# Two conditioned transformer blocks with self-attention, cross-attention and feed-forward layers

A Trainium2 kernel in Tile, and a series of changes to it. Each change is traced through the code, then its result is given.

Six phases (self-attention, cross-attention and feed-forward for each of two layers) run over every batch, and each pair of phase and batch is a job of 8 attention units or 4 feed-forward units. The main loop software-pipelines units: iteration i emits `stage_t` for unit i, `stage_s` for a unit `LEAD_S` ahead, `stage_a` for one further ahead, and then `stage_o` or `ffn_hidden` for unit i. The next job's `prepare` is called in the middle of a job, and `finish` of a job is emitted at the end of the next job's first iteration, or after the loop for the last job. TensorE writes PSUM tiles of the tags `m`, `s` and `t`, VectorE and ScalarE drain them into SBUF tiles, most of them in rotating tags, and GpSimd does SBUF-only elementwise work. Dependencies on tiles and the slot count of each tag order everything; no semaphore is written by hand.

## The inputs

The reference program's inputs, by name, type and shape:

~~~text
x: float32 [16, 256, 256]
cond_1024: float32 [16, 256]
ctx_768: float32 [16, 256, 192]
L0_xcond_ln1_w: float32 [256]
L0_xcond_ln1_b: float32 [256]
L0_xcond_g1_w: float32 [256, 256]
L0_xcond_g1_b: float32 [256]
L0_xcond_b1_w: float32 [256, 256]
L0_xcond_b1_b: float32 [256]
L0_xcond_ln2_w: float32 [256]
L0_xcond_ln2_b: float32 [256]
L0_xcond_g2_w: float32 [256, 256]
L0_xcond_g2_b: float32 [256]
L0_xcond_b2_w: float32 [256, 256]
L0_xcond_b2_b: float32 [256]
L0_xcond_sa_wq: float32 [256, 1024]
L0_xcond_sa_wkv: float32 [256, 2048]
L0_xcond_sa_wo: float32 [1024, 256]
L0_xcond_sa_bo: float32 [256]
L0_xcond_ca_lnc_w: float32 [192]
L0_xcond_ca_lnc_b: float32 [192]
L0_xcond_ca_wq: float32 [256, 1024]
L0_xcond_ca_wkv: float32 [192, 2048]
L0_xcond_ca_wo: float32 [1024, 256]
L0_xcond_ca_bo: float32 [256]
L0_xcond_ff_w1: float32 [256, 1024]
L0_xcond_ff_b1: float32 [1024]
L0_xcond_ff_w2: float32 [1024, 256]
L0_xcond_ff_b2: float32 [256]
L1_xcond_ln1_w: float32 [256]
L1_xcond_ln1_b: float32 [256]
L1_xcond_ln2_w: float32 [256]
L1_xcond_ln2_b: float32 [256]
L1_xcond_ln3_w: float32 [256]
L1_xcond_ln3_b: float32 [256]
L1_xcond_Wqkv: float32 [256, 768]
L1_xcond_bqkv: float32 [768]
L1_xcond_Wos: float32 [256, 256]
L1_xcond_bos: float32 [256]
L1_xcond_Wq: float32 [256, 256]
L1_xcond_bq: float32 [256]
L1_xcond_Wk: float32 [192, 256]
L1_xcond_bk: float32 [256]
L1_xcond_Wv: float32 [192, 256]
L1_xcond_bv: float32 [256]
L1_xcond_Woc: float32 [256, 256]
L1_xcond_boc: float32 [256]
L1_xcond_W1: float32 [256, 1024]
L1_xcond_b1: float32 [1024]
L1_xcond_W2: float32 [1024, 256]
L1_xcond_b2: float32 [256]
L1_xcond_Wmod: float32 [256, 1536]
L1_xcond_bmod: float32 [1536]
~~~

## The kernel

This version passes the check below.

~~~python
from contextlib import ExitStack
import numpy as np
import concourse.bass as bass
import concourse.tile as tile
from concourse import mybir
from concourse.masks import make_identity
from concourse._compat import with_exitstack
F32 = mybir.dt.float32
AF = mybir.ActivationFunctionType
ALU = mybir.AluOpType
AX = mybir.AxisListType
P = 128
N = 256
D = 256
DC = 192
CW = 96
H = 16
EPS = 1e-5
NT = N // P
KC = D // P
LEAD_S = 1
S_BANKS = 4
@with_exitstack
def two_blocks(ctx: ExitStack, tc: tile.TileContext, a: dict, out: bass.AP):
    nc = tc.nc
    NB = a["x"].shape[0]
    assert NB >= 2
    const = ctx.enter_context(tc.tile_pool(name="const", bufs=1))
    resid = ctx.enter_context(tc.tile_pool(name="resid", bufs=1))
    wpool = ctx.enter_context(tc.tile_pool(name="wpool", bufs=2))
    work = ctx.enter_context(tc.tile_pool(name="work", bufs=2))
    stat = ctx.enter_context(tc.tile_pool(name="stat", bufs=4))
    psum = ctx.enter_context(tc.tile_pool(name="psum", bufs=3, space=bass.MemoryType.PSUM))
    def ps(shape, name):
        return psum.tile(shape, F32, tag="m", name=name, bufs=6 - S_BANKS)
    flip = [0]
    def evacuate(dst, src):
        flip[0] ^= 1
        if flip[0]:
            nc.scalar.copy(dst, src)
        else:
            nc.vector.tensor_copy(dst, src)
    ident = const.tile([P, P], F32, name="ident")
    make_identity(nc, ident)
    swap = const.tile([P, P], F32, name="swap")
    ident_pairs = ident.rearrange("p (i two) -> p i two", two=2)
    swap_pairs = swap.rearrange("p (i two) -> p i two", two=2)
    nc.vector.tensor_copy(swap_pairs[:, :, 0:1], ident_pairs[:, :, 1:2])
    nc.vector.tensor_copy(swap_pairs[:, :, 1:2], ident_pairs[:, :, 0:1])
    neg_half = const.tile([P, NT], F32, name="neg_half")
    nc.gpsimd.memset(neg_half, -0.5)
    row_of, n_rows = {}, 0
    for name, size, width in [
        ("L0_xcond_ln1_w", D, P), ("L0_xcond_ln1_b", D, P), ("L0_xcond_g1_b", D, P), ("L0_xcond_b1_b", D, P),
        ("L0_xcond_ln2_w", D, P), ("L0_xcond_ln2_b", D, P), ("L0_xcond_g2_b", D, P), ("L0_xcond_b2_b", D, P),
        ("L0_xcond_ff_b1", 4 * D, P), ("L0_xcond_ca_lnc_w", DC, CW), ("L0_xcond_ca_lnc_b", DC, CW),
        ("L1_xcond_ln1_w", D, P), ("L1_xcond_ln1_b", D, P), ("L1_xcond_ln2_w", D, P), ("L1_xcond_ln2_b", D, P),
        ("L1_xcond_ln3_w", D, P), ("L1_xcond_ln3_b", D, P), ("L1_xcond_bmod", 6 * D, P), ("L1_xcond_b1", 4 * D, P),
    ]:
        row_of[name] = (n_rows, size // width, width)
        n_rows += size // width
    head_rows = {"q1": n_rows, "k1": n_rows + 4, "q2": n_rows + 8, "k2": n_rows + 12}
    n_rows += 16
    rows = const.tile([n_rows, P], F32, name="rows")
    nc.gpsimd.memset(rows, 0.0)
    cols = const.tile([P, n_rows], F32, name="cols")
    def load_rows():
        for name, (r, n, w) in row_of.items():
            nc.sync.dma_start(out=rows[r : r + n, 0:w], in_=a[name].rearrange("(r w) -> r w", w=w))
        for key, src in (
            ("q1", a["L1_xcond_bqkv"][0:D]), ("k1", a["L1_xcond_bqkv"][D : 2 * D]),
            ("q2", a["L1_xcond_bq"]), ("k2", a["L1_xcond_bk"]),
        ):
            r = head_rows[key]
            nc.sync.dma_start(
                out=rows[r : r + 4, :].rearrange("r (j e) -> r j e", e=32)[:, :, 0:16],
                in_=src.rearrange("(r j e) -> r j e", r=4, e=16),
            )
    def column(name, c):
        r, _, w = row_of[name]
        return cols[0:w, r + c : r + c + 1]
    cond = const.tile([NB, D], F32, name="cond")
    nc.sync.dma_start(out=cond, in_=a["cond_1024"])
    load_rows()
    rope = const.tile([P, 2, 2, N], F32, name="rope")
    sig = const.tile([NB, D], F32, name="sig")
    nc.scalar.activation(sig, cond, AF.Sigmoid)
    silu = const.tile([NB, D], F32, name="silu")
    nc.vector.tensor_mul(silu, sig, cond)
    condT = const.tile([P, 2, KC, NB], F32, name="condT")
    pc = ps([P, 2, KC, NB], "p_cond")
    for s, src in enumerate((cond, silu)):
        for c in range(KC):
            nc.tensor.transpose(pc[:, s, c, :], src[:, c * P : (c + 1) * P], ident[:NB, :NB])
    nc.vector.tensor_copy(condT, pc)
    pr = ps([P, n_rows], "p_rows")
    nc.tensor.transpose(pr, rows, ident[:n_rows, :n_rows])
    nc.vector.tensor_copy(cols, pr)
    def load_modulation(shift_w, scale_w, name):
        w = wpool.tile([P, KC, 2, D], F32, tag="mod", name=f"mod_{name}", bufs=1)
        nc.sync.dma_start(out=w[:, :, 0, :], in_=shift_w.rearrange("(c p) m -> p c m", p=P))
        nc.sync.dma_start(out=w[:, :, 1, :], in_=scale_w.rearrange("(c p) m -> p c m", p=P))
        return w
    def modulation(name, which, w, ln_w, ln_b, shift_b, scale_b):
        factor = const.tile([P, KC, NB], F32, name=f"fac_{name}")
        addend = const.tile([P, KC, NB], F32, name=f"add_{name}")
        pm = ps([P, 2, KC, NB], f"p_mod_{name}")
        for s in range(2):
            for m in range(KC):
                for k in range(KC):
                    nc.tensor.matmul(
                        pm[:, s, m, :], w[:, k, s, m * P : (m + 1) * P], condT[:, which, k, :],
                        start=(k == 0), stop=(k == KC - 1),
                    )
        for m in range(KC):
            one = stat.tile([P, NB], F32, tag="one", name=f"one_{name}_{m}")
            nc.vector.tensor_scalar(one, pm[:, 1, m, :], scale_b(m), 1.0, ALU.add, ALU.add)
            nc.vector.tensor_scalar(factor[:, m, :], one, ln_w(m), None, ALU.mult)
            nc.vector.tensor_scalar(one, one, ln_b(m), None, ALU.mult)
            nc.vector.scalar_tensor_tensor(addend[:, m, :], pm[:, 0, m, :], shift_b(m), one, ALU.add, ALU.add)
        return factor, addend
    def layer0_modulation(i):
        w = load_modulation(a[f"L0_xcond_b{i}_w"], a[f"L0_xcond_g{i}_w"], f"a{i}")
        return lambda: modulation(
            f"a{i}", 0, w,
            lambda m: column(f"L0_xcond_ln{i}_w", m), lambda m: column(f"L0_xcond_ln{i}_b", m),
            lambda m: column(f"L0_xcond_b{i}_b", m), lambda m: column(f"L0_xcond_g{i}_b", m),
        )
    def layer1_modulation(i):
        at = 2 * (i - 1) * D
        w = load_modulation(
            a["L1_xcond_Wmod"][:, at : at + D], a["L1_xcond_Wmod"][:, at + D : at + 2 * D], f"b{i}"
        )
        c = at // P
        return lambda: modulation(
            f"b{i}", 1, w,
            lambda m: column(f"L1_xcond_ln{i}_w", m), lambda m: column(f"L1_xcond_ln{i}_b", m),
            lambda m: column("L1_xcond_bmod", c + m), lambda m: column("L1_xcond_bmod", c + KC + m),
        )
    xs = []
    def load_x(b):
        t = resid.tile([P, NT, D], F32, tag=f"x{b}", name=f"x{b}")
        nc.sync.dma_start(out=t, in_=a["x"][b].rearrange("(t p) d -> p t d", p=P))
        xs.append(t)
    def chunked(src, p=P):
        return src.rearrange("(c p) m -> p c m", p=p)
    def broadcast_row(src, tag, name):
        t = wpool.tile([P, D], F32, tag=tag, name=name)
        nc.sync.dma_start(out=t, in_=src.partition_broadcast(P))
        return t
    def wtile(shape, tag, name):
        return wpool.tile(shape, F32, tag=tag, name=name)
    def load_layer0_attention(kind):
        pre = f"L0_xcond_{kind}_"
        kp = P if kind == "sa" else CW
        wq = wtile([P, KC, H * 64], "wq", f"wq_{kind}")
        wkv = wtile([kp, 2, 2 * H * 64], "wkv", f"wkv_{kind}")
        wo = wtile([P, 8, D], "wo", f"wo_{kind}")
        for half in range(2):
            cut = slice(half * 512, (half + 1) * 512)
            nc.sync.dma_start(out=wq[:, :, cut], in_=chunked(a[pre + "wq"])[:, :, cut])
            nc.sync.dma_start(out=wkv[:, :, cut], in_=chunked(a[pre + "wkv"], kp)[:, :, cut])
            cut = slice(1024 + half * 512, 1024 + (half + 1) * 512)
            nc.sync.dma_start(out=wkv[:, :, cut], in_=chunked(a[pre + "wkv"], kp)[:, :, cut])
        nc.sync.dma_start(out=wo, in_=chunked(a[pre + "wo"]))
        return {"wq": wq, "wk": wkv, "wv": wkv[:, :, H * 64 :], "wo": wo,
                "bo": broadcast_row(a[pre + "bo"], "bo", f"bo_{kind}")}
    def spread(dst, src):
        nc.gpsimd.memset(dst, 0.0)
        for c in range(2):
            nc.gpsimd.tensor_copy(
                dst[:, c, :].rearrange("p (h e) -> p h e", e=32)[:, :, 0:16],
                src[:, c, :].rearrange("p (h e) -> p h e", e=16),
            )
    def load_layer1_self():
        raw = wtile([P, KC, 3 * D], "wkv", "wqkv_b")
        nc.sync.dma_start(out=raw, in_=chunked(a["L1_xcond_Wqkv"]))
        wide = wtile([P, 2, KC, H * 32], "wq", "wide_b1")
        spread(wide[:, 0], raw[:, :, 0:D])
        spread(wide[:, 1], raw[:, :, D : 2 * D])
        wo = wtile([P, KC, D], "wo", "wo_b1")
        nc.sync.dma_start(out=wo, in_=chunked(a["L1_xcond_Wos"]))
        return {"wq": wide[:, 0], "wk": wide[:, 1], "wv": raw[:, :, 2 * D :], "wo": wo,
                "bo": broadcast_row(a["L1_xcond_bos"], "bo", "bo_b1"),
                "bv": broadcast_row(a["L1_xcond_bqkv"][2 * D : 3 * D], "bv", "bv_b1"), "bias": ("q1", "k1")}
    def load_layer1_cross():
        raw = wtile([P, 3, 2, D], "wkv", "wqkv_c")
        nc.sync.dma_start(out=raw[:, 0], in_=chunked(a["L1_xcond_Wq"]))
        nc.sync.dma_start(out=raw[0:CW, 1], in_=chunked(a["L1_xcond_Wk"], CW))
        nc.sync.dma_start(out=raw[0:CW, 2], in_=chunked(a["L1_xcond_Wv"], CW))
        wide = wtile([P, 2, 2, H * 32], "wq", "wide_b2")
        spread(wide[:, 0], raw[:, 0])
        spread(wide[0:CW, 1], raw[0:CW, 1])
        wo = wtile([P, KC, D], "wo", "wo_b2")
        nc.sync.dma_start(out=wo, in_=chunked(a["L1_xcond_Woc"]))
        return {"wq": wide[:, 0], "wk": wide[0:CW, 1], "wv": raw[0:CW, 2], "wo": wo,
                "bo": broadcast_row(a["L1_xcond_boc"], "bo", "bo_b2"),
                "bv": broadcast_row(a["L1_xcond_bv"], "bv", "bv_b2"), "bias": ("q2", "k2")}
    def load_ffn(w1n, w2n, b1n, b2n, key):
        w1 = wtile([P, KC, 4 * D], "wq", f"w1_{key}")
        w2 = wtile([P, 8, D], "wo", f"w2_{key}")
        nc.sync.dma_start(out=w1, in_=chunked(a[w1n]))
        nc.sync.dma_start(out=w2, in_=chunked(a[w2n]))
        return {"w1": w1, "w2": w2, "b1": b1n, "bo": broadcast_row(a[b2n], "bo", f"bo_{key}")}
    def normalized(src, width, name):
        st = stat.tile([P, NT, 6], F32, tag="bn", name=f"bn_{name}")
        mv = stat.tile([P, NT, 2], F32, tag="mv", name=f"mv_{name}")
        for t in range(NT):
            nc.vector.bn_stats(st[:, t, :], src[:, t, :])
        for t in range(NT):
            nc.vector.bn_aggr(mv[:, t, :], st[:, t, :])
        ve = stat.tile([P, NT], F32, tag="ve", name=f"ve_{name}")
        nc.vector.tensor_scalar(ve, mv[:, :, 1], EPS, None, ALU.add)
        rstd = stat.tile([P, NT], F32, tag="rstd", name=f"rstd_{name}")
        nc.gpsimd.tensor_tensor(rstd, ve, neg_half, ALU.pow)
        xh = work.tile([P, NT, width], F32, tag="xh", name=f"xh_{name}")
        for t in range(NT):
            nc.vector.tensor_scalar(
                xh[:, t, :], src[:, t, :], mv[:, t, 0:1], rstd[:, t : t + 1], ALU.subtract, ALU.mult
            )
        return xh
    def transposed(src, cw, name):
        pt = ps([cw, 2, N], f"p_{name}")
        for c in range(2):
            for t in range(NT):
                nc.tensor.transpose(
                    pt[:, c, t * P : (t + 1) * P], src[:, t, c * cw : (c + 1) * cw], ident
                )
        return pt
    def affine(pt, cw, scale, bias, tag, name):
        dst = work.tile([cw, 2, N], F32, tag=tag, name=name)
        nc.scalar.activation(dst[:, 0, :], pt[:, 0, :], AF.Identity, bias=bias(0), scale=scale(0))
        nc.vector.tensor_scalar(dst[:, 1, :], pt[:, 1, :], scale(1), bias(1), ALU.mult, ALU.add)
        return dst
    ctx_tiles = {}
    def load_ctx(job):
        t = work.tile([P, NT, DC], F32, tag="ctx", name=f"ctx_{job['key']}", bufs=3)
        nc.sync.dma_start(out=t, in_=a["ctx_768"][job["b"]].rearrange("(t p) d -> p t d", p=P))
        ctx_tiles[job["key"]] = t
    def prepare(job):
        b, key, w = job["b"], job["key"], job["phase"]["w"]
        factor, addend = job["phase"]["mod"]
        xh = normalized(xs[b], D, key)
        for t in range(NT):
            nc.gpsimd.tensor_tensor(xs[b][:, t, :], xs[b][:, t, :], w["bo"], ALU.add)
        job["hT"] = hT = affine(
            transposed(xh, P, f"hT_{key}"), P,
            lambda c: factor[:, c, b : b + 1], lambda c: addend[:, c, b : b + 1], "hT", f"hT_{key}",
        )
        if job["kind"] == "ffn":
            return
        kT, kp = hT, P
        if job["cross"]:
            kp = CW
            src = ctx_tiles.pop(key)
            if job["layer"] == 0:
                pt = transposed(normalized(src, DC, f"c{key}"), CW, f"cT_{key}")
                kT = affine(
                    pt, CW, lambda c: column("L0_xcond_ca_lnc_w", c), lambda c: column("L0_xcond_ca_lnc_b", c),
                    "cT", f"cT_{key}",
                )
            else:
                kT = work.tile([CW, 2, N], F32, tag="cT", name=f"cT_{key}")
                evacuate(kT, transposed(src, CW, f"cT_{key}"))
        job["kT"] = kT
        job["v"] = []
        if job["layer"] == 0:
            for half in range(2):
                v = work.tile([P, NT, 512], F32, tag="v", name=f"v_{key}_{half}", bufs=3)
                for t in range(NT):
                    pv = ps([P, 512], f"p_v_{key}_{half}_{t}")
                    for k in range(2):
                        nc.tensor.matmul(
                            pv, kT[:, k, t * P : (t + 1) * P], w["wv"][:, k, half * 512 : (half + 1) * 512],
                            start=(k == 0), stop=(k == 1),
                        )
                    evacuate(v[:, t, :], pv)
                job["v"].append(v)
        else:
            v = work.tile([P, NT, D], F32, tag="v", name=f"v_{key}", bufs=3)
            pv = ps([P, NT, D], f"p_v_{key}")
            for t in range(NT):
                for k in range(2):
                    nc.tensor.matmul(
                        pv[:, t, :], kT[:, k, t * P : (t + 1) * P], w["wv"][:, k, :],
                        start=(k == 0), stop=(k == 1),
                    )
            for t in range(NT):
                nc.vector.tensor_tensor(v[:, t, :], pv[:, t, :], w["bv"], ALU.add)
            job["v"].append(v)
    def project(job, chunk):
        w, key = job["phase"]["w"], job["key"]
        pq = ps([P, 2, N], f"p_qk_{key}_{chunk}")
        for s, (wt, src) in enumerate(((w["wq"], job["hT"]), (w["wk"], job["kT"]))):
            for k in range(2):
                nc.tensor.matmul(
                    pq[:, s, :], wt[:, k, chunk * P : (chunk + 1) * P], src[:, k, :],
                    start=(k == 0), stop=(k == 1),
                )
        return pq
    def stage_a(job, u):
        key = job["key"]
        if job["layer"] == 0:
            pq = project(job, u)
            plain = work.tile([P, 2, N], F32, tag="plain", name=f"plain_{key}_{u}")
            nc.scalar.copy(plain, pq)
            pw = ps([P, 2, N], f"p_sw_{key}_{u}")
            nc.tensor.matmul(pw, swap, plain, start=True, stop=True)
            turned = work.tile([P, 2, N], F32, tag="turned", name=f"turned_{key}_{u}")
            nc.gpsimd.tensor_tensor(turned, plain, rope[:, 0], ALU.mult)
            qk = work.tile([P, 2, N], F32, tag="qk", name=f"qk_{key}_{u}", bufs=4)
            nc.vector.tensor_tensor(qk, pw, rope[:, 1], ALU.mult)
            nc.gpsimd.tensor_tensor(qk, qk, turned, ALU.add)
            job["qk"][u] = (qk, 0, 64)
        elif u % 2 == 0:
            chunk = u // 2
            qb, kb = (head_rows[n] + chunk for n in job["phase"]["w"]["bias"])
            pq = project(job, chunk)
            qk = work.tile([P, 2, N], F32, tag="qk", name=f"qk_{key}_{u}", bufs=4)
            nc.vector.tensor_scalar(qk[:, 0, :], pq[:, 0, :], cols[:, qb : qb + 1], 0.25, ALU.add, ALU.mult)
            nc.scalar.activation(qk[:, 1, :], pq[:, 1, :], AF.Identity, bias=cols[:, kb : kb + 1])
            job["qk"][u] = (qk, 0, 16)
            job["qk"][u + 1] = (qk, 64, 16)
    def stage_s(job, u):
        key = job["key"]
        qk, at, hd = job["qk"].pop(u)
        step = 64 if job["layer"] == 0 else 32
        pr = work.tile([P, 2, NT, N], F32, tag="pr", name=f"pr_{key}_{u}", bufs=3)
        top = stat.tile([P, 2, NT], F32, tag="top", name=f"top_{key}_{u}")
        total = stat.tile([P, 2, NT], F32, tag="total", name=f"total_{key}_{u}")
        for j in range(2):
            r = at + j * step
            sc = psum.tile([P, NT, N], F32, tag="s", name=f"p_s_{key}_{u}_{j}", bufs=S_BANKS)
            for t in range(NT):
                nc.tensor.matmul(
                    sc[:, t, :], qk[r : r + hd, 0, t * P : (t + 1) * P], qk[r : r + hd, 1, :],
                    start=True, stop=True,
                )
            nc.vector.tensor_reduce(top[:, j, :], sc, AX.X, ALU.max, negate=True)
            for t in range(NT):
                nc.scalar.activation(
                    pr[:, j, t, :], sc[:, t, :], AF.Exp, bias=top[:, j, t : t + 1],
                    accum_out=total[:, j, t : t + 1],
                )
        inv = stat.tile([P, 2, NT], F32, tag="inv", name=f"inv_{key}_{u}")
        nc.vector.reciprocal(inv, total)
        job["soft"][u] = (pr, inv)
    def stage_t(job, u):
        key = job["key"]
        pr, inv = job["soft"].pop(u)
        prTs = []
        for j in range(2):
            pt = psum.tile([P, 2, N], F32, tag="t", name=f"p_t_{key}_{u}_{j}", bufs=2)
            for c in range(2):
                for t in range(NT):
                    nc.tensor.transpose(
                        pt[:, c, t * P : (t + 1) * P], pr[:, j, t, c * P : (c + 1) * P], ident
                    )
            prT = work.tile([P, 2, N], F32, tag="prT", name=f"prT_{key}_{u}_{j}", bufs=3)
            evacuate(prT, pt)
            prTs.append(prT)
        job["prT"][u] = (prTs, inv)
    def stage_o(job, u):
        key = job["key"]
        hd = 64 if job["layer"] == 0 else 16
        prTs, inv = job["prT"].pop(u)
        per = 512 // hd if job["layer"] == 0 else H
        v = job["v"][2 * u // per]
        po = ps([P, NT, 2, hd], f"p_o_{key}_{u}")
        for j in range(2):
            at = ((2 * u + j) % per) * hd
            for t in range(NT):
                for c in range(2):
                    nc.tensor.matmul(
                        po[:, t, j, :], prTs[j][:, c, t * P : (t + 1) * P], v[:, c, at : at + hd],
                        start=(c == 0), stop=(c == 1),
                    )
        units = 4 if job["layer"] == 0 else 8
        if u % units == 0:
            job["o"].append(work.tile([P, NT, 2 * units * hd], F32, tag="o", name=f"o_{key}_{u}", bufs=3))
        dst = job["o"][-1][:, :, (u % units) * 2 * hd : (u % units + 1) * 2 * hd]
        nc.vector.tensor_tensor(
            dst.rearrange("p t (j e) -> p t j e", e=hd), po,
            inv.rearrange("p j t -> p t j").unsqueeze(3).to_broadcast([P, NT, 2, hd]), ALU.mult,
        )
    def add_to_x(job, parts, wt, n):
        b, key = job["b"], job["key"]
        py = ps([P, NT, D], f"p_y_{key}")
        for t in range(NT):
            for c in range(n):
                nc.tensor.matmul(
                    py[:, t, :], parts[c // 2][:, c % 2, t * P : (t + 1) * P], wt[:, c, :],
                    start=(c == 0), stop=(c == n - 1),
                )
        nc.vector.tensor_tensor(xs[b], py, xs[b], ALU.add)
    def finish_attention(job):
        key = job["key"]
        n = 8 if job["layer"] == 0 else 2
        parts = []
        for i in range(n // 2):
            src = job["o"][i // 2][:, :, (i % 2) * 2 * P : (i % 2 + 1) * 2 * P]
            oT = work.tile([P, 2, N], F32, tag="part", name=f"oT_{key}_{i}", bufs=6)
            evacuate(oT, transposed(src, P, f"oT_{key}_{i}"))
            parts.append(oT)
        add_to_x(job, parts, job["phase"]["w"]["wo"], n)
    def ffn_hidden(job, u):
        w, key = job["phase"]["w"], job["key"]
        ph = ps([P, 2, N], f"p_h_{key}_{u}")
        g = work.tile([P, 2, N], F32, tag="part", name=f"g_{key}_{u}", bufs=6)
        for c in range(2):
            for k in range(KC):
                nc.tensor.matmul(
                    ph[:, c, :], w["w1"][:, k, (2 * u + c) * P : (2 * u + c + 1) * P], job["hT"][:, k, :],
                    start=(k == 0), stop=(k == KC - 1),
                )
        for c in range(2):
            nc.scalar.activation(g[:, c, :], ph[:, c, :], AF.Gelu, bias=column(w["b1"], 2 * u + c))
        job["parts"].append(g)
    def finish(job):
        if job["kind"] == "ffn":
            add_to_x(job, job["parts"], job["phase"]["w"]["w2"], 8)
        else:
            finish_attention(job)
        if job["last"]:
            nc.sync.dma_start(out=out[job["b"]].rearrange("(t p) d -> p t d", p=P), in_=xs[job["b"]])
    phases = [
        {"layer": 0, "kind": "attn", "cross": False, "load": lambda: load_layer0_attention("sa"),
         "mod_load": lambda: layer0_modulation(1)},
        {"layer": 0, "kind": "attn", "cross": True, "load": lambda: load_layer0_attention("ca"), "mod_load": None},
        {"layer": 0, "kind": "ffn", "cross": False, "mod_load": lambda: layer0_modulation(2),
         "load": lambda: load_ffn("L0_xcond_ff_w1", "L0_xcond_ff_w2", "L0_xcond_ff_b1", "L0_xcond_ff_b2", "a")},
        {"layer": 1, "kind": "attn", "cross": False, "load": load_layer1_self, "mod_load": lambda: layer1_modulation(1)},
        {"layer": 1, "kind": "attn", "cross": True, "load": load_layer1_cross, "mod_load": lambda: layer1_modulation(2)},
        {"layer": 1, "kind": "ffn", "cross": False, "mod_load": lambda: layer1_modulation(3),
         "load": lambda: load_ffn("L1_xcond_W1", "L1_xcond_W2", "L1_xcond_b1", "L1_xcond_b2", "b")},
    ]
    def load_phase(p):
        ph = phases[p]
        make_mod = ph["mod_load"]() if ph["mod_load"] else None
        ph["w"] = ph["load"]()
        ph["mod"] = make_mod() if make_mod else phases[p - 1]["mod"]
    jobs, units = [], []
    for p, ph in enumerate(phases):
        for b in range(NB):
            job = {"phase": ph, "p": p, "layer": ph["layer"], "kind": ph["kind"], "cross": ph["cross"], "b": b,
                   "key": f"{p}_{b}", "qk": {}, "soft": {}, "prT": {}, "o": [], "parts": [], "last": p == len(phases) - 1}
            n = 8 if ph["kind"] == "attn" else 4
            units += [(len(jobs), u, n) for u in range(n)]
            jobs.append(job)
    def ahead(i, stage):
        if i < len(units):
            j, u, _ = units[i]
            if jobs[j]["kind"] == "attn":
                stage(jobs[j], u)
    load_x(0)
    load_phase(0)
    nc.sync.dma_start(out=rope, in_=a["rope"])
    for b in range(1, NB):
        load_x(b)
    for j in range(2):
        if j < len(jobs) and jobs[j]["cross"]:
            load_ctx(jobs[j])
    prepare(jobs[0])
    for i in range(LEAD_S + 1):
        ahead(i, stage_a)
    for i in range(LEAD_S):
        ahead(i, stage_s)
    done = None
    for i, (j, u, n) in enumerate(units):
        job = jobs[j]
        if u == 0 and job["b"] == 0 and job["p"] + 1 < len(phases):
            load_phase(job["p"] + 1)
        if u == (4 if job["kind"] == "attn" else 1):
            if j + 2 < len(jobs) and jobs[j + 2]["cross"]:
                load_ctx(jobs[j + 2])
            if j + 1 < len(jobs):
                prepare(jobs[j + 1])
        ahead(i, stage_t)
        ahead(i + LEAD_S, stage_s)
        ahead(i + LEAD_S + 1, stage_a)
        if job["kind"] == "ffn":
            ffn_hidden(job, u)
        else:
            stage_o(job, u)
        if done is not None:
            finish(done)
            done = None
        if u == n - 1:
            done = job
    finish(done)
def rope_tables():
    d = np.arange(P) % 64
    inv = 1.0 / np.float32(10000.0) ** (2 * (d // 2) / 64).astype(np.float32)
    ang = (inv.astype(np.float32)[:, None] * np.arange(N, dtype=np.float32)[None, :]).astype(np.float64)
    sign = np.where(d % 2 == 0, -1.0, 1.0)[:, None]
    cos, sin = np.cos(ang), sign * np.sin(ang)
    return np.stack([np.stack([cos * 0.125, cos], 1), np.stack([sin * 0.125, sin], 1)], 1).astype(np.float32)
def kernel(**inputs):
    import concourse.bacc as bacc
    from concourse.bass_utils import run_bass_kernel_spmd as run
    nc = bacc.Bacc("TRN2", target_bir_lowering=False, num_devices=1)
    arrays, aps = {}, {}
    for name, value in {**inputs, "rope": rope_tables()}.items():
        v = np.ascontiguousarray(value)
        arrays[f"in_{name}"] = v
        aps[name] = nc.dram_tensor(f"in_{name}", v.shape, mybir.dt.from_np(v.dtype), kind="ExternalInput").ap()
    out = nc.dram_tensor("out_0", inputs["x"].shape, F32, kind="ExternalOutput").ap()
    with tile.TileContext(nc) as tc:
        two_blocks(tc, aps, out)
    return run(nc, [arrays], core_ids=[0]).results[0]["out_0"]
~~~

## The check

Each version is built for the chip and then run in the instruction-level simulator with its race detector on. The run must end, and the outputs must be finite and agree with the reference within bounds. A version can fail by a data race (a PSUM bank conflict among them), a semaphore race, a deadlock, NaN or inf, wrong values, a read of memory that it has not written, or a refusal by the build. The simulator fills memory that was never written with NaN and refuses most reads of bytes that still belong to an earlier tile. Tile gives a tile its slot at its first write; tiles of one tag take their slots in the order in which the code first writes them, while other ready work may be reordered; a deadlock over slots is found when the kernel is built.

## Change 1, to the kernel above

~~~diff
--- before.py
+++ after.py
@@ -18,13 +18,12 @@
 EPS = 1e-5
 NT = N // P
 KC = D // P
-LEAD_S = 1
-S_BANKS = 4
+SB=4
+LEAD_S = 2
 @with_exitstack
 def two_blocks(ctx: ExitStack, tc: tile.TileContext, a: dict, out: bass.AP):
     nc = tc.nc
     NB = a["x"].shape[0]
-    assert NB >= 2
     const = ctx.enter_context(tc.tile_pool(name="const", bufs=1))
     resid = ctx.enter_context(tc.tile_pool(name="resid", bufs=1))
     wpool = ctx.enter_context(tc.tile_pool(name="wpool", bufs=2))
@@ -32,7 +31,7 @@
     stat = ctx.enter_context(tc.tile_pool(name="stat", bufs=4))
     psum = ctx.enter_context(tc.tile_pool(name="psum", bufs=3, space=bass.MemoryType.PSUM))
     def ps(shape, name):
-        return psum.tile(shape, F32, tag="m", name=name, bufs=6 - S_BANKS)
+        return psum.tile(shape, F32, tag="m", name=name, bufs=6 - SB)
     flip = [0]
     def evacuate(dst, src):
         flip[0] ^= 1
@@ -330,7 +329,7 @@
         total = stat.tile([P, 2, NT], F32, tag="total", name=f"total_{key}_{u}")
         for j in range(2):
             r = at + j * step
-            sc = psum.tile([P, NT, N], F32, tag="s", name=f"p_s_{key}_{u}_{j}", bufs=S_BANKS)
+            sc = psum.tile([P, NT, N], F32, tag="s", name=f"p_s_{key}_{u}_{j}", bufs=SB)
             for t in range(NT):
                 nc.tensor.matmul(
                     sc[:, t, :], qk[r : r + hd, 0, t * P : (t + 1) * P], qk[r : r + hd, 1, :],
~~~

The change raises `LEAD_S` from 1 to 2, renames `S_BANKS` to `SB` with its value still 4, and drops `assert NB >= 2`. Two things are to be checked: whether the three `pr` and four `inv` slots cover every tile live between `stage_s(i + 2)` and its readers in `stage_t` and `stage_o`, and whether `prepare` precedes the next job's first `stage_a` when an `ffn` job has four units.

Iteration i runs `ahead(i, stage_t)`, then `ahead(i + LEAD_S, stage_s)`, then `stage_o`. When unit i + 2 first writes `pr`, the code has already emitted the `stage_t` of units up to i, so only unit i + 1 still has a reader ahead: two live tiles for three slots. `inv` is read in `stage_o`, so units i and i + 1 are still live and unit i + 2 makes three of four slots.

`ahead(i + LEAD_S + 1, stage_a)` reaches the next job's unit 0 at u = n - 3, which is u = 5 for 8 units and u = 1 for 4. `prepare` is called at u = 4 or u = 1, and within its iteration it stands above all three `ahead` calls, so `job["hT"]` and `job["kT"]` exist.

At u = 4 the next job's second `v` tile takes the slot of `job["v"][0]`, last read by `stage_o` at u = 3, one iteration earlier. Its `pv` tiles therefore drain and both `m` banks return. Both uses of `S_BANKS` are renamed, and the assert, which held in the kernel above, emits no instruction.

Verdict: it passes the check.

Result: the version passed the check.

## Change 2, on top of change 1

~~~diff
--- before.py
+++ after.py
@@ -18,7 +18,7 @@
 EPS = 1e-5
 NT = N // P
 KC = D // P
-SB=4
+SB=3
 LEAD_S = 2
 @with_exitstack
 def two_blocks(ctx: ExitStack, tc: tile.TileContext, a: dict, out: bass.AP):
@@ -469,7 +469,7 @@
         job = jobs[j]
         if u == 0 and job["b"] == 0 and job["p"] + 1 < len(phases):
             load_phase(job["p"] + 1)
-        if u == (4 if job["kind"] == "attn" else 1):
+        if u == n // 2 - 1:
             if j + 2 < len(jobs) and jobs[j + 2]["cross"]:
                 load_ctx(jobs[j + 2])
             if j + 1 < len(jobs):
~~~

The change lowers `SB` from 4 to 3, which gives tag `m` three banks, and moves the `prepare` call of attention jobs from `u == 4` to `u == 3`. Two things are to be checked: whether `stage_o` can obtain an `m` bank for `po` while `prepare`'s `pv` tiles await a slot of tag `v`, and whether three `s` banks suffice for the `sc` tiles with `LEAD_S = 2`.

At u = 3 of a layer 0 attention job that another one follows, tag `v` holds `job["v"][0]`, `job["v"][1]` and the next job's first half: three of three. The second half needs the slot of `job["v"][0]`, whose last reader is `stage_o` at u = 3, later in the same iteration. Until then its two `pv` tiles occupy two `m` banks. `bufs=6 - SB` is 3, so one bank still rotates: `pq` is drained by `nc.scalar.copy(plain, pq)`, `pw` by the multiply into `qk`, and then `po` takes the bank. None of these needs the waiting tile. The matmuls into `po` end the use of `job["v"][0]`, its slot passes on, and both `pv` tiles evacuate.

Each `sc` is read by `tensor_reduce` and two `AF.Exp` activations in its own pass over j, before the next `sc` is written. Their `pr` output has three slots, and only unit i + 1 still awaits `stage_t`. No `sc` waits for later code. Banks total 3 + 3 + 2 = 8, the count in the Trainium skill's page "PSUM — Partial Sum Buffer".

Verdict: it passes the check.

Result: the version passed the check.

## Change 3, on top of change 1

~~~diff
--- before.py
+++ after.py
@@ -24,6 +24,7 @@
 def two_blocks(ctx: ExitStack, tc: tile.TileContext, a: dict, out: bass.AP):
     nc = tc.nc
     NB = a["x"].shape[0]
+    assert NB >= 2
     const = ctx.enter_context(tc.tile_pool(name="const", bufs=1))
     resid = ctx.enter_context(tc.tile_pool(name="resid", bufs=1))
     wpool = ctx.enter_context(tc.tile_pool(name="wpool", bufs=2))
@@ -469,7 +470,7 @@
         job = jobs[j]
         if u == 0 and job["b"] == 0 and job["p"] + 1 < len(phases):
             load_phase(job["p"] + 1)
-        if u == (4 if job["kind"] == "attn" else 1):
+        if u == n // 2 - 1:
             if j + 2 < len(jobs) and jobs[j + 2]["cross"]:
                 load_ctx(jobs[j + 2])
             if j + 1 < len(jobs):
~~~

The change restores `assert NB >= 2` and calls `prepare` for the next job at `u == n // 2 - 1`, which is 3 instead of 4 for attention. Two things are to be checked: whether `finish(done)` updates `xs[b]` before `prepare` normalizes it, and whether `po` of `stage_o` can get one of two `m` banks while the second half's `pv` tiles await a `v` slot.

`done = job` is set at u = n - 1, and `finish(done)` runs at the end of the following job's u = 0 iteration. `prepare` for job j + 1 runs at u = 3 or u = 1 of job j. With two or more batches, the last job that updated that `xs[b]` is j - 1 or earlier, so its `finish` comes first. This place holds.

Take u = 3 of the first job. Tag `v` has three slots, held by `job["v"][0]`, `job["v"][1]` and the next job's first half. The second half's `pv` tiles for t = 0 and t = 1 take both `m` banks, since `bufs=6 - SB` is 2, and each waits in `evacuate(v[:, t, :], pv)` for a `v` slot.

The next `m` tiles in code order are `pq` of unit 6, its `pw`, then `po` of unit 3. `pq` finds no bank, and `po` cannot overtake it within the tag. Only `stage_o` at u = 3 ends the reading of `job["v"][0]`, and it needs `po`. So `v` waits for `po`, `po` for a `pv` bank, and `pv` for `v`: a closed circle.

Verdict: it deadlocks.

Result: the version deadlocked.

~~~text
DeadlockException: Deadlock detected!
Tile w1_a_8770 (needed by I-8772, InstDMACopy from kernel.py::202) is waiting for a slot of tag 'wq' of pool 'wpool' (bufs=2); all of that tag's slots are held by wq_ca_312, wq_sa_131.
Tile w2_a_8771 (needed by I-8773, InstDMACopy from kernel.py::203) is waiting for a slot of tag 'wo' of pool 'wpool' (bufs=2); all of that tag's slots are held by wo_ca_314, wo_sa_133.
Tile bo_a_8774 (needed by I-8775, InstDMACopy from kernel.py::149) is waiting for a slot of tag 'bo' of pool 'wpool' (bufs=2); all of that tag's slots are held by bo_ca_322, bo_sa_141.
Tile ctx_1_3_9561 (needed by I-9562, InstDMACopy from kernel.py::238) is waiting for a slot of tag 'ctx' of pool 'work' (bufs=3); all of that tag's slots are held by ctx_1_0_7896, ctx_1_1_8427, ctx_1_2_9009.
[cut]
~~~

## Change 4, on top of change 2

~~~diff
--- before.py
+++ after.py
@@ -19,7 +19,7 @@
 NT = N // P
 KC = D // P
 SB=3
-LEAD_S = 2
+LEAD_S = 1
 @with_exitstack
 def two_blocks(ctx: ExitStack, tc: tile.TileContext, a: dict, out: bass.AP):
     nc = tc.nc
~~~

The change lowers `LEAD_S` from 2 to 1, keeping `SB=3` and the `prepare` call at `u == n // 2 - 1`. Two things are to be checked: whether the `m` requests of `stage_a` and `stage_o` can be met at `u == 3` while `prepare`'s `pv` tiles await a `v` slot, and whether each `stage_s` finds its `job["qk"]` entry already made by `stage_a`.

`prepare` at u = 3 of a layer 0 attention job that another one follows leaves the next job's second `v` tile without a slot: `job["v"][0]`, `job["v"][1]` and the new first half hold all three. Two `pv` tiles keep two of the three `m` banks, because `bufs=6 - SB` is 3. After them the tag's code order is `pq` and `pw` of unit 5, then `po` of unit 3. The third bank serves them in turn: `nc.scalar.copy(plain, pq)` frees it, the multiply into `qk` frees it again, and `po` gets it. `stage_o` at u = 3 is the last reader of `job["v"][0]`, so the waiting tile receives that slot and both `pv` tiles drain.

Before the loop, `stage_a` runs for units 0 and 1 and `stage_s` for unit 0. In iteration i, `stage_s` takes unit i + 1, whose `stage_a` was called in iteration i - 1. In layer 1 an odd unit has no own work in `stage_a`, but the even unit before it sets `job["qk"][u + 1]`. Every `job["qk"].pop(u)` therefore finds its entry.

Verdict: it passes the check.

Result: the version passed the check.

## Change 5, on top of change 1

~~~diff
--- before.py
+++ after.py
@@ -18,8 +18,8 @@
 EPS = 1e-5
 NT = N // P
 KC = D // P
-SB=4
-LEAD_S = 2
+SB=3
+LEAD_S = 1
 @with_exitstack
 def two_blocks(ctx: ExitStack, tc: tile.TileContext, a: dict, out: bass.AP):
     nc = tc.nc
~~~

The change lowers `SB` from 4 to 3, moving one PSUM bank from tag `s` to tag `m`, and lowers `LEAD_S` from 2 to 1. Two things are to be checked: whether three `s` banks let successive `stage_s` calls place two `sc` tiles each without a circular wait, and whether `stage_a(i + 2)` of a next job's first unit always follows that job's `prepare`.

`stage_s` writes two `sc` tiles, one per j. `tensor_reduce` and two `AF.Exp` activations read each of them, all in the same pass, before the code writes the next `sc`. The activations write `pr`, which has three slots. With `LEAD_S = 1`, iteration i calls `stage_t` for unit i before `stage_s` for unit i + 1, so every earlier `pr` tile already has its last reader in the code. An `sc` tile waits only for earlier work, and three banks form no circle. Tags `s`, `m` and `t` use 3 + 3 + 2 banks, the eight that the Trainium skill's page "PSUM — Partial Sum Buffer" lists.

`ahead(i + LEAD_S + 1, stage_a)` is now i + 2, which reaches the next job's unit 0 at u = 6 of an attention job and u = 2 of an `ffn` job. `prepare` is called at u = 4 and u = 1, two and one iterations earlier. At u = 4 the next job's second `v` tile inherits the slot of `job["v"][0]`, whose last reader, `stage_o` at u = 3, is already emitted.

Verdict: it passes the check.

Result: the version passed the check.

## Change 6, on top of change 5

~~~diff
--- before.py
+++ after.py
@@ -24,6 +24,7 @@
 def two_blocks(ctx: ExitStack, tc: tile.TileContext, a: dict, out: bass.AP):
     nc = tc.nc
     NB = a["x"].shape[0]
+    assert NB >= 2
     const = ctx.enter_context(tc.tile_pool(name="const", bufs=1))
     resid = ctx.enter_context(tc.tile_pool(name="resid", bufs=1))
     wpool = ctx.enter_context(tc.tile_pool(name="wpool", bufs=2))
@@ -469,7 +470,7 @@
         job = jobs[j]
         if u == 0 and job["b"] == 0 and job["p"] + 1 < len(phases):
             load_phase(job["p"] + 1)
-        if u == (4 if job["kind"] == "attn" else 1):
+        if u == n // 2 - 1:
             if j + 2 < len(jobs) and jobs[j + 2]["cross"]:
                 load_ctx(jobs[j + 2])
             if j + 1 < len(jobs):
~~~

The change restores `assert NB >= 2` and moves `prepare` for the next job from `u == 4` to `u == 3` in attention jobs, with `SB=3` and `LEAD_S = 1` kept. Two things are to be checked: whether `finish(done)` comes before `prepare` reads `xs[b]`, and whether three `m` banks let `stage_a` and `stage_o` proceed while `pv` tiles wait for the slot of `job["v"][0]`.

`finish(done)` for job j - 1 stands at the end of the u = 0 iteration of job j, while `prepare` for job j + 1 runs at u = 3, or at u = 1 for `ffn`. The restored assert also stands in the kernel above, so the input has two or more batches. The last update of the `xs[b]` that job j + 1 normalizes belongs to job j + 1 - `NB`, which is j - 1 or earlier. Its `add_to_x` is emitted first, and the dependency on `xs[b]` orders the read behind it.

At u = 3 of a layer 0 attention job that another one follows, the three `v` slots hold `job["v"][0]`, `job["v"][1]` and the next first half. The second half's two `pv` tiles keep two `m` banks of the three that `bufs=6 - SB` gives. The remaining bank passes from `pq` of unit 5, freed by the copy into `plain`, to `pw`, freed by the multiply into `qk`, to `po` of unit 3. The matmuls into `po` are the last readers of `job["v"][0]`. Its slot goes to the waiting `v` tile, and both `pv` banks empty.

Verdict: it passes the check.

Result: the version passed the check.

## Change 7, on top of change 2

~~~diff
--- before.py
+++ after.py
@@ -18,7 +18,7 @@
 EPS = 1e-5
 NT = N // P
 KC = D // P
-SB=3
+SB=4
 LEAD_S = 2
 @with_exitstack
 def two_blocks(ctx: ExitStack, tc: tile.TileContext, a: dict, out: bass.AP):
~~~

The change raises `SB` from 3 to 4, which leaves tag `m` two PSUM banks, while `prepare` stays at `u == n // 2 - 1` and `LEAD_S` at 2. Two things are to be checked: whether `stage_a` and `stage_o` can obtain `m` banks while `prepare`'s `pv` tiles await a `v` slot, and whether the `pr` tiles live at `LEAD_S = 2` fit their three slots.

`bufs=6 - SB` is now 2. At u = 3 of the first job, `prepare` writes the next job's first `v` half into the last free slot, so `job["v"][0]`, `job["v"][1]` and that half hold all three. The second half's `pv` tiles for t = 0 and t = 1 then take both `m` banks, and each can be freed only by `evacuate(v[:, t, :], pv)`, which needs a slot for a fourth `v` tile.

After them in tag `m` come `pq` of unit 6 from `stage_a`, its `pw`, and `po` of unit 3 from `stage_o`, in that order. `pq` has no bank, and `po` stands behind it. `2 * u // per` is 0 for u = 3, so this `stage_o` is the last reader of `job["v"][0]`, and without `po` it never runs. The `v` tile waits for `stage_o`, `stage_o` for a bank, and the banks for the `v` tile.

The `pr` tiles are not at fault: when unit i + 2 writes its own, only unit i + 1 still has a `stage_t` to come, two of three slots. The circle over `v` and `m` alone stops the build.

Verdict: it deadlocks.

Result: the version deadlocked.

~~~text
DeadlockException: Deadlock detected!
Tile w1_a_8770 (needed by I-8772, InstDMACopy from kernel.py::201) is waiting for a slot of tag 'wq' of pool 'wpool' (bufs=2); all of that tag's slots are held by wq_ca_312, wq_sa_131.
Tile w2_a_8771 (needed by I-8773, InstDMACopy from kernel.py::202) is waiting for a slot of tag 'wo' of pool 'wpool' (bufs=2); all of that tag's slots are held by wo_ca_314, wo_sa_133.
Tile bo_a_8774 (needed by I-8775, InstDMACopy from kernel.py::148) is waiting for a slot of tag 'bo' of pool 'wpool' (bufs=2); all of that tag's slots are held by bo_ca_322, bo_sa_141.
Tile ctx_1_3_9561 (needed by I-9562, InstDMACopy from kernel.py::237) is waiting for a slot of tag 'ctx' of pool 'work' (bufs=3); all of that tag's slots are held by ctx_1_0_7896, ctx_1_1_8427, ctx_1_2_9009.
[cut]
~~~

## Change 8, to the kernel above

~~~diff
--- before.py
+++ after.py
@@ -470,7 +470,7 @@
         job = jobs[j]
         if u == 0 and job["b"] == 0 and job["p"] + 1 < len(phases):
             load_phase(job["p"] + 1)
-        if u == (4 if job["kind"] == "attn" else 1):
+        if u == n // 2 - 1:
             if j + 2 < len(jobs) and jobs[j + 2]["cross"]:
                 load_ctx(jobs[j + 2])
             if j + 1 < len(jobs):
~~~

The change replaces the `prepare` condition by `u == n // 2 - 1`, which is 3 instead of 4 for attention jobs and still 1 for `ffn` jobs. Two things are to be checked: whether the next job's second `v` tile can get one of three slots without blocking the `m` bank that `stage_o` needs for `po`, and whether `load_ctx` fills `ctx_tiles` before `prepare` pops its key.

At u = 3 of the first job, `prepare` stands above the stage calls of that iteration. Units 0 to 3 read `job["v"][0]`, since `2 * u // per` is 0 for them, so `stage_o` at u = 3, emitted after `prepare`, is its last reader. The three `v` slots hold `job["v"][0]`, `job["v"][1]` and the next job's first half. The second half has none.

Its `pv` tiles for t = 0 and t = 1 take the two `m` banks, `6 - S_BANKS`, and wait in `evacuate(v[:, t, :], pv)`. Next in the tag's code order are `pq` of unit 5, `pw`, and `po` of unit 3. `pq` gets no bank and `po` cannot pass it. Without `po`, `job["v"][0]` keeps its slot; without that slot, neither `pv` is copied; without that copy, no bank returns. The circle is closed.

The second place is in order: `load_ctx(jobs[j + 2])` runs one job before the `prepare` that pops that key, and the first two jobs are handled ahead of the loop. The slot circle alone decides, and the build finds it.

Verdict: it deadlocks.

Result: the version deadlocked.

~~~text
DeadlockException: Deadlock detected!
Tile w1_a_8739 (needed by I-8741, InstDMACopy from kernel.py::202) is waiting for a slot of tag 'wq' of pool 'wpool' (bufs=2); all of that tag's slots are held by wq_ca_281, wq_sa_131.
Tile w2_a_8740 (needed by I-8742, InstDMACopy from kernel.py::203) is waiting for a slot of tag 'wo' of pool 'wpool' (bufs=2); all of that tag's slots are held by wo_ca_283, wo_sa_133.
Tile bo_a_8743 (needed by I-8744, InstDMACopy from kernel.py::149) is waiting for a slot of tag 'bo' of pool 'wpool' (bufs=2); all of that tag's slots are held by bo_ca_291, bo_sa_141.
Tile ctx_1_3_9530 (needed by I-9531, InstDMACopy from kernel.py::238) is waiting for a slot of tag 'ctx' of pool 'work' (bufs=3); all of that tag's slots are held by ctx_1_0_7865, ctx_1_1_8396, ctx_1_2_8978.
[cut]
~~~
